# Moving the low-part subtraction of the three-way bf16 split of B and C from the Pool engine to the Vector engine in a bidirectional Mamba plus MoE block

A Trainium2 kernel in raw Bass, reviewed for correctness before it was run.

## The reference

~~~python
import numpy as np
import jax
import jax.numpy as jnp
def _softmax(x, axis=-1):
    return jax.nn.softmax(x, axis=axis)
def _gelu(x):
    return jax.nn.gelu(x, approximate=True)
def _silu(x):
    return jax.nn.silu(x)
def _sigmoid(x):
    return jax.nn.sigmoid(x)
def _layernorm(x, axis=-1, eps=1e-05):
    m = jnp.mean(x, axis=axis, keepdims=True)
    v = jnp.var(x, axis=axis, keepdims=True)
    return (x - m) / jnp.sqrt(v + eps)
def _scatter_add(tgt, idx, src, axis=0):
    return tgt.at[idx].add(src)
def _segment_sum(src, seg, n):
    return jax.ops.segment_sum(src, seg, n)
kernel_name = 'mk_recurrent_d1_jaxref_r4_5c5fb3'
def setup_inputs(seed: int=0):
    np.random.seed(seed)
    _w = jnp.asarray
    def _L0_attn_setup():
        import jax, jax.numpy as jnp
        import numpy as np
        D_INNER, D_STATE, DT_RANK = (256, 16, 32)
        def _selective_scan(x, x_proj_w, dt_proj_w, dt_proj_b, A_log, Dp):
            A = -jnp.exp(A_log)
            dbc = jnp.einsum('bld,nd->bln', x, x_proj_w)
            delta, Bm, Cm = jnp.split(dbc, [DT_RANK, DT_RANK + D_STATE], axis=-1)
            delta = jax.nn.softplus(jnp.einsum('blr,dr->bld', delta, dt_proj_w) + dt_proj_b)
            deltaA = jnp.exp(delta[..., None] * A)
            BX = delta[..., None] * Bm[:, :, None, :] * x[..., None]
            def comb(e1, e2):
                a1, b1 = e1
                a2, b2 = e2
                return (a2 * a1, a2 * b1 + b2)
            _, hs = jax.lax.associative_scan(comb, (deltaA, BX), axis=1)
            y = jnp.einsum('blds,bls->bld', hs, Cm)
            return y + Dp * x
        key = jax.random.key(seed)
        ks = jax.random.split(key, 12)
        B, L = (4, 512)
        A_row = jnp.log(jnp.arange(1, D_STATE + 1, dtype=jnp.float32))
        A_log = jnp.tile(A_row[None, :], (D_INNER, 1))
        s = 0.02
        return {'x': jax.random.normal(ks[0], (B, L, D_INNER), jnp.float32), 'x_proj_w': jax.random.normal(ks[1], (DT_RANK + 2 * D_STATE, D_INNER), jnp.float32) * s, 'dt_proj_w': jax.random.normal(ks[2], (D_INNER, DT_RANK), jnp.float32) * DT_RANK ** (-0.5), 'dt_proj_b': jax.random.normal(ks[3], (D_INNER,), jnp.float32) * 0.1 - 4.0, 'A_log': A_log, 'D': jnp.ones((D_INNER,), jnp.float32), 'x_proj_b_w': jax.random.normal(ks[4], (DT_RANK + 2 * D_STATE, D_INNER), jnp.float32) * s, 'dt_proj_b_w': jax.random.normal(ks[5], (D_INNER, DT_RANK), jnp.float32) * DT_RANK ** (-0.5), 'dt_proj_b_b': jax.random.normal(ks[6], (D_INNER,), jnp.float32) * 0.1 - 4.0, 'A_b_log': A_log, 'D_b': jnp.ones((D_INNER,), jnp.float32)}
    _L0_attn_in = _L0_attn_setup()
    def _L0_ffn_setup():
        import jax, jax.numpy as jnp
        import numpy as np
        B, S, H = (8, 1024, 256)
        NAV = 128
        E = 8
        F = 2 * H
        key = jax.random.key(seed)
        ks = jax.random.split(key, 12)
        def w(k, shape, fan_in):
            return jax.random.normal(k, shape, dtype=jnp.float32) / np.sqrt(fan_in)
        return {'hidden_states': jax.random.normal(ks[0], (B, S, H), dtype=jnp.float32), 'Wp1': w(ks[1], (H, NAV), H), 'bp1': jnp.zeros((NAV,), jnp.float32), 'Wp2': w(ks[2], (NAV, E), NAV), 'bp2': jnp.zeros((E,), jnp.float32), 'W1': w(ks[3], (E, H, F), H), 'b1': jnp.zeros((E, F), jnp.float32), 'W2': w(ks[4], (E, F, H), F), 'b2': jnp.zeros((E, H), jnp.float32), 'Wo': w(ks[5], (H, H), H), 'bo': jnp.zeros((H,), jnp.float32)}
    _L0_ffn_in = _L0_ffn_setup()
    _d = {'L0_attn_x': _L0_attn_in['x'], 'L0_attn_x_proj_w': _L0_attn_in['x_proj_w'], 'L0_attn_dt_proj_w': _L0_attn_in['dt_proj_w'], 'L0_attn_dt_proj_b': _L0_attn_in['dt_proj_b'], 'L0_attn_A_log': _L0_attn_in['A_log'], 'L0_attn_D': _L0_attn_in['D'], 'L0_attn_x_proj_b_w': _L0_attn_in['x_proj_b_w'], 'L0_attn_dt_proj_b_w': _L0_attn_in['dt_proj_b_w'], 'L0_attn_dt_proj_b_b': _L0_attn_in['dt_proj_b_b'], 'L0_attn_A_b_log': _L0_attn_in['A_b_log'], 'L0_attn_D_b': _L0_attn_in['D_b'], 'L0_ffn_Wp1': _L0_ffn_in['Wp1'], 'L0_ffn_bp1': _L0_ffn_in['bp1'], 'L0_ffn_Wp2': _L0_ffn_in['Wp2'], 'L0_ffn_bp2': _L0_ffn_in['bp2'], 'L0_ffn_W1': _L0_ffn_in['W1'], 'L0_ffn_b1': _L0_ffn_in['b1'], 'L0_ffn_W2': _L0_ffn_in['W2'], 'L0_ffn_b2': _L0_ffn_in['b2'], 'L0_ffn_Wo': _L0_ffn_in['Wo'], 'L0_ffn_bo': _L0_ffn_in['bo']}
    _x0 = _d['L0_attn_x']
    _d['L0_attn_x'] = jax.random.normal(jax.random.fold_in(jax.random.key(seed), 1), (32, 512, 256), dtype=_x0.dtype)
    del _x0
    return _d
def reference(L0_attn_x, L0_attn_x_proj_w, L0_attn_dt_proj_w, L0_attn_dt_proj_b, L0_attn_A_log, L0_attn_D, L0_attn_x_proj_b_w, L0_attn_dt_proj_b_w, L0_attn_dt_proj_b_b, L0_attn_A_b_log, L0_attn_D_b, L0_ffn_Wp1, L0_ffn_bp1, L0_ffn_Wp2, L0_ffn_bp2, L0_ffn_W1, L0_ffn_b1, L0_ffn_W2, L0_ffn_b2, L0_ffn_Wo, L0_ffn_bo):
    def _L0_attn_ref(x, x_proj_w, dt_proj_w, dt_proj_b, A_log, D, x_proj_b_w, dt_proj_b_w, dt_proj_b_b, A_b_log, D_b):
        import jax, jax.numpy as jnp
        import numpy as np
        D_INNER, D_STATE, DT_RANK = (256, 16, 32)
        def _selective_scan(x, x_proj_w, dt_proj_w, dt_proj_b, A_log, Dp):
            A = -jnp.exp(A_log)
            dbc = jnp.einsum('bld,nd->bln', x, x_proj_w)
            delta, Bm, Cm = jnp.split(dbc, [DT_RANK, DT_RANK + D_STATE], axis=-1)
            delta = jax.nn.softplus(jnp.einsum('blr,dr->bld', delta, dt_proj_w) + dt_proj_b)
            deltaA = jnp.exp(delta[..., None] * A)
            BX = delta[..., None] * Bm[:, :, None, :] * x[..., None]
            def comb(e1, e2):
                a1, b1 = e1
                a2, b2 = e2
                return (a2 * a1, a2 * b1 + b2)
            _, hs = jax.lax.associative_scan(comb, (deltaA, BX), axis=1)
            y = jnp.einsum('blds,bls->bld', hs, Cm)
            return y + Dp * x
        y = _selective_scan(x, x_proj_w, dt_proj_w, dt_proj_b, A_log, D)
        xb = x[:, ::-1]
        yb = _selective_scan(xb, x_proj_b_w, dt_proj_b_w, dt_proj_b_b, A_b_log, D_b)
        return y + yb[:, ::-1]
    def _L0_ffn_ref(hidden_states, Wp1, bp1, Wp2, bp2, W1, b1, W2, b2, Wo, bo):
        import jax, jax.numpy as jnp
        import numpy as np
        B, S, H = (8, 1024, 256)
        NAV = 128
        E = 8
        F = 2 * H
        last = hidden_states[:, -1, :]
        logits = jax.nn.gelu(last @ Wp1 + bp1, approximate=False) @ Wp2 + bp2
        action_probs = jax.nn.softmax(logits, axis=-1)
        sel = jnp.argmax(action_probs, axis=-1)
        w1 = W1[sel]
        w2 = W2[sel]
        h = jax.nn.gelu(jnp.einsum('bsh,bhf->bsf', hidden_states, w1) + b1[sel][:, None, :], approximate=False)
        reasoned = jnp.einsum('bsf,bfh->bsh', h, w2) + b2[sel][:, None, :]
        out = reasoned @ Wo + bo
        return hidden_states + 0.3 * out
    x = L0_attn_x
    xn = _layernorm(x, axis=-1)
    s = _L0_attn_ref(xn, L0_attn_x_proj_w, L0_attn_dt_proj_w, L0_attn_dt_proj_b, L0_attn_A_log, L0_attn_D, L0_attn_x_proj_b_w, L0_attn_dt_proj_b_w, L0_attn_dt_proj_b_b, L0_attn_A_b_log, L0_attn_D_b)
    g = _silu(_L0_ffn_ref(xn, L0_ffn_Wp1, L0_ffn_bp1, L0_ffn_Wp2, L0_ffn_bp2, L0_ffn_W1, L0_ffn_b1, L0_ffn_W2, L0_ffn_b2, L0_ffn_Wo, L0_ffn_bo))
    x = x + s * g
    return x
_drawn_inputs = setup_inputs
def setup_inputs(seed=0):
    import zlib
    import numpy as np
    out = dict(_drawn_inputs(seed))
    spreads = {'L0_attn_D': (1.0, 0.2),
     'L0_attn_D_b': (1.0, 0.2),
     'L0_ffn_bp1': (0.0, 0.1),
     'L0_ffn_bp2': (0.0, 0.1),
     'L0_ffn_b1': (0.0, 0.774),
     'L0_ffn_b2': (0.0, 0.505),
     'L0_ffn_bo': (0.0, 0.496)}
    factors = {'L0_attn_x_proj_w': 8.0,
     'L0_attn_dt_proj_w': 8.0,
     'L0_attn_dt_proj_b': 8.0,
     'L0_attn_A_log': 8.0,
     'L0_attn_x_proj_b_w': 8.0,
     'L0_attn_dt_proj_b_w': 8.0,
     'L0_attn_dt_proj_b_b': 8.0,
     'L0_attn_A_b_log': 8.0}
    for name, (base, spread) in spreads.items():
        noise = np.random.default_rng([zlib.crc32(name.encode()), seed]).standard_normal(out[name].shape)
        drawn = base * np.exp(spread * noise) if base else spread * noise
        out[name] = jnp.asarray(drawn.astype(out[name].dtype))
    for name, factor in factors.items():
        out[name] = (out[name] * factor).astype(out[name].dtype)
    return out
~~~

## The kernel before

This version failed with a data race:

~~~text
RaceCondition: Serialization hazard (Pool instruction with Q7 core 4 reading SBUF partitions 64-79 then Pool instruction with Q7 core 0 reading SBUF partitions 64-79): the earlier instruction is Pool instruction #22 and engine Pool is only synchronized with Pool instructions through #20 when the current instruction issues; two Q7 cores both reading, or both writing, the same 16 SBUF partitions at the same time can corrupt data and hang the Pool engine (seen on trn2 hardware). Make the Pool engine wait for the earlier instruction's completion before it issues the current one.
Earlier instruction:
I-347 :  PL TensorTensor wait:S[scan_done]>=14 out=[dt.float32@bx_set+2048:[[4096, 128], [1, 1024]]] in=[dt.float32@dx_set:[[4096, 128], [1, 1024]], dt.float32@b_sb_set+1024:[[2048, 128], [0, 2], [1, 512]]] op=AluOpType.mult  update:S[bx_done]++1
Current instruction:
I-349 :  PL TensorTensor wait:S[mid_done]>=6 out=[dt.bfloat16@bc3_set+132096:[[2048, 32], [1, 512]]] in=[dt.float32@rest_set+65536:[[1024, 32], [1, 512]], dt.bfloat16@mid_set+65536:[[1024, 32], [1, 512]]] op=AluOpType.subtract  update:S[lo_done]++1
~~~

~~~python
import concourse.bass as bass
from concourse import mybir
from contextlib import ExitStack
def mamba_moe_block(nc, x, xw_f, dtw_f, dtb_f, alog_f, d_f, xw_b, dtw_b, dtb_b, alog_b, d_b,
                    wp1, bp1, wp2, bp2, w1, b1, w2, b2, wo, bo, out):
    f32, bf16, u32 = mybir.dt.float32, mybir.dt.bfloat16, mybir.dt.uint32
    ALU, ACT = mybir.AluOpType, mybir.ActivationFunctionType
    NB, T, D = x.shape
    P = 128
    DT = D // P
    C = T // P
    N = alog_f.shape[1]
    R = dtw_f.shape[1]
    NE, _, F = w1.shape
    FT = F // P
    H = P // 2
    STEPS = 2 * N
    UNITS = 17
    RING = 4
    AHEAD = 3
    EPS = 1e-5
    ctx = ExitStack()
    with ctx:
        def sb(name, shape, dt=f32):
            return ctx.enter_context(nc.sbuf_tensor(name, shape, dt))
        def pb(name):
            return ctx.enter_context(nc.psum_tensor(name, [P, T], f32))
        def sem(name):
            return ctx.enter_context(nc.semaphore(name))
        ident = sb("ident", [P, P])
        ident2 = sb("ident2", [P, H])
        sel3a = sb("sel3a", [96, 32])
        sel3 = sb("sel3", [96, 32])
        selector = sb("selector", [96, 32, P], bf16)
        ones_row = sb("ones_row", [1, P])
        eps = sb("eps", [P, 1])
        xw_raw = sb("xw_raw", [P, D])
        dtw_raw = sb("dtw_raw", [P, DT, 2 * R])
        wx_delta = sb("wx_delta", [P, DT, 2 * R])
        wx_bc = sb("wx_bc", [P, 2, DT, 96])
        dtw = sb("dtw", [2 * R, DT, P])
        dtb = sb("dtb", [P, 2, DT])
        alog = sb("alog", [P, 2, DT, N])
        rate = sb("rate", [P, 2, DT, N])
        dskip = sb("dskip", [P, 2, DT])
        dsum = sb("dsum", [P, DT])
        diag_d = sb("diag_d", [P, DT, H])
        wo_sb = sb("wo_sb", [P, DT, D])
        bo_row = sb("bo_row", [1, D])
        xl = sb("xl", [NB, D])
        xl_stats = sb("xl_stats", [NB, 6])
        xl_mv = sb("xl_mv", [NB, 2])
        xl_ln = sb("xl_ln", [NB, 1])
        xl_rs = sb("xl_rs", [NB, 1])
        xl_shift = sb("xl_shift", [NB, 1])
        xnl = sb("xnl", [NB, D])
        xlT = sb("xlT", [P, DT, NB])
        wp1_sb = sb("wp1_sb", [P, DT, P])
        bp1_sb = sb("bp1_sb", [P, 1])
        wp2_sb = sb("wp2_sb", [P, NE])
        bp2_row = sb("bp2_row", [1, NE])
        hA = sb("hA", [P, NB])
        lmax = sb("lmax", [NB, 8])
        lneg = sb("lneg", [NB, 1])
        lexp = sb("lexp", [NB, NE])
        lsum = sb("lsum", [NB, 1])
        lrec = sb("lrec", [NB, 1])
        probs = sb("probs", [NB, NE])
        pmax = sb("pmax", [NB, 8])
        pidx = sb("pidx", [NB, 8], u32)
        expert_row = sb("expert_row", [1, NB], u32)
        xin = sb("xin", [P, C, D])
        stats = sb("stats", [P, C, 6])
        mv = sb("mv", [P, C, 2])
        lnv = sb("lnv", [P, C])
        rs = sb("rs", [P, C])
        shift = sb("shift", [P, C])
        xn = sb("xn", [P, C, D])
        xnT = sb("xnT", [P, DT, T])
        dpr = sb("dpr", [2 * R, T])
        bc3 = sb("bc3", [96, 2, 2, T], bf16)
        rest = sb("rest", [96, 2, T])
        mid = sb("mid", [96, 2, T], bf16)
        ex = sb("ex", [P, 2, DT, T])
        relu = sb("relu", [P, 2, DT, T])
        one_ex = sb("one_ex", [P, 2, DT, T])
        lg = sb("lg", [P, 2, DT, T])
        delta = sb("delta", [P, 2, 2, DT, T])
        dx = sb("dx", [P, 2, 2, DT, T])
        w1_sb = sb("w1_sb", [P, DT, F])
        w2_sb = sb("w2_sb", [P, FT, D])
        b1_sb = sb("b1_sb", [P, FT])
        b2_sb = sb("b2_sb", [P, DT])
        hT = sb("hT", [P, FT, T])
        rT = sb("rT", [P, DT, T])
        zz = sb("zz", [P, C, D])
        gate = sb("gate", [P, 2, C, D])
        b_sb = sb("b_sb", [P, RING, T])
        bx = sb("bx", [P, RING, DT, T])
        hs = sb("hs", [P, 2, DT, T])
        hc = sb("hc", [P, RING, DT, T])
        ysb = sb("ysb", [P, 2, T])
        xres = sb("xres", [P, C, D])
        og = sb("og", [P, C, D])
        decay = [pb("decay0"), pb("decay1")]
        cps = [pb("c0"), pb("c1")]
        bps = pb("b0")
        yps = [pb("y0"), pb("y1")]
        pf = pb("front_bank")
        s_wload, s_rload = sem("weights_loaded"), sem("router_loaded")
        s_ident0, s_ident, s_const, s_sel = (sem(n) for n in ("ident0", "ident_ready", "const_ready", "sel_ready"))
        s_wT, s_wev, s_aexp, s_rate = (sem(n) for n in ("wT_ready", "wT_copied", "a_exp", "rate_ready"))
        s_rv, s_ra, s_rp = sem("router_dve"), sem("router_act"), sem("router_pe")
        s_sel_row = sem("expert_row_ready")
        s_x, s_xr, s_w = sem("x_loaded"), sem("xres_loaded"), sem("expert_loaded")
        s_bn, s_mv, s_ln, s_rs, s_shift = (sem(n) for n in ("bn_done", "mv_done", "ln_done", "rs_done", "shift_done"))
        s_xn, s_xnT = sem("xn_done"), sem("xnT_done")
        s_pf, s_pffree = sem("front_bank_full"), sem("front_bank_free")
        s_dpr, s_hi, s_rest, s_mid, s_lo = (sem(n) for n in ("dpr_done", "hi_done", "rest_done", "mid_done", "lo_done"))
        s_abs, s_relu, s_ex, s_onex, s_lg = (sem(n) for n in ("abs_done", "relu_done", "ex_done", "onex_done", "lg_done"))
        s_corr, s_sum, s_delta, s_dx = (sem(n) for n in ("corr_done", "sum_done", "delta_done", "dx_done"))
        s_gelu, s_r, s_zz, s_gate = (sem(n) for n in ("gelu_done", "r_done", "zz_done", "gate_done"))
        s_bps, s_bsb, s_bx = sem("b_psum"), sem("b_sbuf"), sem("bx_done")
        s_decay, s_scan, s_cps, s_hc, s_red = (sem(n) for n in ("decay_done", "scan_done", "c_psum", "hc_done", "sum_states_done"))
        s_yev, s_y, s_yfree = sem("y_copied"), sem("y_tokens"), sem("y_tokens_free")
        s_yg, s_out, s_store = sem("yg_done"), sem("out_done"), sem("stored")
        def wait(eng, s, value):
            if not isinstance(value, int) or value > 0:
                eng.wait_ge(s, value)
        def rows(body):
            def run(eng):
                for par in range(2):
                    body(par, par, False)
                if NB > 4:
                    with eng.Fori(1, NB // 2 - 1) as i:
                        for par in range(2):
                            body(i * 2 + par, par, False)
                for par in range(2):
                    body(NB - 2 + par, par, par == 1)
            return run
        x_rows = x.rearrange("b (p c) d -> b p (c d)", c=C)
        out_rows = out.rearrange("b (p c) d -> b p (c d)", c=C)
        w1_v = w1.rearrange("e (k p) f -> e p k f", p=P)
        w2_v = w2.rearrange("e (k p) d -> e p k d", p=P)
        b1_v = b1.rearrange("e (k p) -> e p k", p=P)
        b2_v = b2.rearrange("e (k p) -> e p k", p=P)
        def one(view, row):
            return view[row] if isinstance(row, int) else view[bass.ds(row, 1)].squeeze(0)
        block = ctx.enter_context(nc.Block())
        @block.sync
        def _(sp):
            sp.dma_start(xl[:, :], x[:, T - 1, :]).then_inc(s_rload, 16)
            sp.dma_start(wp1_sb[:, :, :], wp1.rearrange("(k p) n -> p k n", p=P)).then_inc(s_rload, 16)
            sp.dma_start(bp1_sb[:, :], bp1.rearrange("(p a) -> p a", a=1)).then_inc(s_rload, 16)
            sp.dma_start(wp2_sb[:, :], wp2).then_inc(s_rload, 16)
            sp.dma_start(bp2_row[:, :], bp2.rearrange("(a n) -> a n", a=1)).then_inc(s_rload, 16)
            sp.dma_start(xin[:, :, :], x_rows[0].rearrange("p (c d) -> p c d", c=C)).then_inc(s_x, 16)
            for g, w in enumerate((xw_f, xw_b)):
                sp.dma_start(xw_raw[64 * g:64 * g + 64, :], w).then_inc(s_wload, 16)
            for g, w in enumerate((dtw_f, dtw_b)):
                sp.dma_start(dtw_raw[:, :, R * g:R * g + R], w.rearrange("(k p) r -> p k r", p=P)).then_inc(s_wload, 16)
            for g, (bias, al, dd) in enumerate(((dtb_f, alog_f, d_f), (dtb_b, alog_b, d_b))):
                sp.dma_start(dtb[:, g, :], bias.rearrange("(k p) -> p k", p=P), allow_slow_non_contiguous=True).then_inc(s_wload, 16)
                sp.dma_start(alog[:, g, :, :], al.rearrange("(k p) n -> p k n", p=P)).then_inc(s_wload, 16)
                sp.dma_start(dskip[:, g, :], dd.rearrange("(k p) -> p k", p=P), allow_slow_non_contiguous=True).then_inc(s_wload, 16)
            sp.dma_start(wo_sb[:, :, :], wo.rearrange("(k p) n -> p k n", p=P)).then_inc(s_wload, 16)
            sp.dma_start(bo_row[:, :], bo.rearrange("(a n) -> a n", a=1)).then_inc(s_wload, 16)
            sp.wait_ge(s_rv, 10)
            sp.dma_start(expert_row[:, :], pidx[:, 0:1], allow_slow_non_contiguous=True).then_inc(s_sel_row, 16)
            sp.wait_ge(s_sel_row, 16)
            def load_expert(row):
                wait(sp, s_r, row * 2)
                sel = sp.value_load(expert_row[0:1, row:row + 1] if isinstance(row, int) else expert_row[0:1, bass.ds(row, 1)],
                                    min_val=0, max_val=NE - 1)
                sp.dma_start(w1_sb[:, :, :], one(w1_v, sel)).then_inc(s_w, 16)
                sp.dma_start(w2_sb[:, :, :], one(w2_v, sel)).then_inc(s_w, 16)
                sp.dma_start(b1_sb[:, :], one(b1_v, sel), allow_slow_non_contiguous=True).then_inc(s_w, 16)
                sp.dma_start(b2_sb[:, :], one(b2_v, sel), allow_slow_non_contiguous=True).then_inc(s_w, 16)
            def load_x(row):
                wait(sp, s_xn, row * C)
                sp.dma_start(xin[:, :, :].rearrange("p c d -> p (c d)"), one(x_rows, row)).then_inc(s_x, 16)
            def store(row):
                wait(sp, s_out, row + 1)
                sp.dma_start(one(out_rows, row), og[:, :, :].rearrange("p c d -> p (c d)")).then_inc(s_store, 16)
            def load_residual(row):
                wait(sp, s_out, row)
                sp.dma_start(xres[:, :, :].rearrange("p c d -> p (c d)"), one(x_rows, row)).then_inc(s_xr, 16)
            load_expert(0)
            def body(row, par, last):
                if not last:
                    load_x(row + 1)
                    load_expert(row + 1)
                if isinstance(row, int) and row == 0:
                    load_residual(row)
                else:
                    store(row - 1)
                    load_residual(row)
            rows(body)(sp)
            store(NB - 1)
            sp.wait_ge(s_store, 16 * NB)
        @block.gpsimd
        def _(pool):
            nc.gpsimd.memset(ident[:, :], 0.0).then_inc(s_ident0, 1)
            nc.gpsimd.memset(ones_row[:, :], 1.0).then_inc(s_const, 1)
            nc.gpsimd.memset(eps[:, :], EPS).then_inc(s_const, 1)
            pool.wait_ge(s_ident0, 1)
            nc.gpsimd.affine_select(out=ident[:, :], in_=ident[:, :], compare_op=ALU.not_equal, fill=1.0, base=0,
                                    pattern=[[-1, P]], channel_multiplier=1).then_inc(s_ident, 1)
            def low_part(row, par, g):
                pool.wait_ge(s_mid, row * 4 + 2 * g + 2)
                nc.gpsimd.tensor_tensor(bc3[64:96, par, g, :], rest[64:96, g, :], mid[64:96, g, :],
                                        ALU.subtract).then_inc(s_lo, 1)
            def times_b(row, par, s):
                g = s // N
                pool.wait_ge(s_bsb, row * STEPS + s + 1)
                if s % N == 0:
                    pool.wait_ge(s_dx, row * 2 + g + 1)
                wait(pool, s_scan, row * 2 * STEPS + 2 * (s - RING) + 2)
                nc.gpsimd.tensor_tensor(bx[:, s % RING, :, :], dx[:, par, g, :, :],
                                        b_sb[:, s % RING, :].unsqueeze(1).broadcast_to([P, DT, T]),
                                        ALU.mult).then_inc(s_bx, 1)
            for g in range(2):
                low_part(0, 0, g)
            def body(row, par, last):
                for s in range(STEPS):
                    times_b(row, par, s)
                    if not last and s in (10, 12):
                        low_part(row + 1, 1 - par, (s - 10) // 2)
            rows(body)(pool)
        @block.scalar
        def _(act):
            A = nc.scalar.activation
            act.wait_ge(s_wload, 12 * 16)
            A(rate[:, :, :, :].rearrange("p a k n -> p (a k n)"), alog[:, :, :, :].rearrange("p a k n -> p (a k n)"),
              ACT.Exp).then_inc(s_aexp, 1)
            act.wait_ge(s_const, 2)
            act.wait_ge(s_rv, 2)
            A(xl_ln[:, :], xl_mv[:, 1:2], ACT.Ln, bias=eps[0:NB, :]).then_inc(s_ra, 1)
            act.wait_ge(s_ra, 1)
            A(xl_rs[:, :], xl_ln[:, :], ACT.Exp, scale=-0.5).then_inc(s_ra, 1)
            act.wait_ge(s_rv, 3)
            A(xnl[:, :], xl[:, :], ACT.Identity, scale=xl_rs[:, :], bias=xl_shift[:, :]).then_inc(s_ra, 1)
            act.wait_ge(s_rp, 2)
            A(hA[:, :], pf[:, 256:256 + NB], ACT.Gelu, bias=bp1_sb[:, :]).then_inc(s_ra, 1)
            act.wait_ge(s_rv, 6)
            A(lexp[:, :], pf[0:NB, 384:384 + NE], ACT.Exp, bias=lneg[:, :], accum_out=lsum[:, :]).then_inc(s_ra, 1)
            def normalise_scale(row):
                act.wait_ge(s_mv, row * C + C)
                wait(act, s_shift, row)
                A(lnv[:, :], mv[:, :, 1], ACT.Ln, bias=eps[:, :]).then_inc(s_ln, 1)
                act.wait_ge(s_ln, row + 1)
                A(rs[:, :], lnv[:, :], ACT.Exp, scale=-0.5).then_inc(s_rs, 1)
            def normalise(row):
                act.wait_ge(s_shift, row + 1)
                wait(act, s_zz, row * 2)
                for c in range(C):
                    A(xn[:, c, :], xin[:, c, :], ACT.Identity, scale=rs[:, c:c + 1], bias=shift[:, c:c + 1]).then_inc(s_xn, 1)
            def copy_xnT(row, k):
                act.wait_ge(s_pf, row * UNITS + k + 1)
                if k == 0:
                    wait(act, s_red, (row - 1) * STEPS + 1)
                    wait(act, s_dx, row * 2)
                A(xnT[:, k, :].rearrange("p (q c) -> p c q", c=C), pf[:, :].rearrange("p (c q) -> p c q", c=C),
                  ACT.Copy).then_inc(s_xnT, 1)
                act.wait_ge(s_xnT, row * 2 + k + 1)
                act.sem_inc(s_pffree, 1)
            def copy_delta_low(row):
                act.wait_ge(s_pf, row * UNITS + 3)
                A(dpr[:, :], pf[0:2 * R, :], ACT.Copy).then_inc(s_pffree, 1)
            def high_part(row, par, g):
                act.wait_ge(s_pf, row * UNITS + 4 + g)
                wait(act, s_bps, (row - 1) * STEPS)
                A(bc3[:, par, g, :], pf[0:96, :], ACT.Copy).then_inc(s_hi, 1)
            def middle_part(row, par, g):
                act.wait_ge(s_rest, row * 2 + g + 1)
                A(bc3[32:64, par, g, :], rest[32:64, g, :], ACT.Copy).then_inc(s_mid, 1)
                wait(act, s_lo, row * 2 - 1 + g)
                A(mid[64:96, g, :], rest[64:96, g, :], ACT.Copy).then_inc(s_mid, 1)
            def absolute(row, q):
                g, k = q // DT, q % DT
                act.wait_ge(s_pf, row * UNITS + 6 + q)
                wait(act, s_corr, (row - 1) * 2 + g + 1)
                A(ex[:, g, k, :], pf[:, :], ACT.Abs, bias=dtb[:, g, k:k + 1]).then_inc(s_abs, 1)
                wait(act, s_delta, (row - 1) * 2 + g + 1)
                A(relu[:, g, k, :], pf[:, :], ACT.Relu, bias=dtb[:, g, k:k + 1]).then_inc(s_pffree, 1)
            def exp_abs(row, g):
                act.wait_ge(s_abs, row * 4 + 2 * g + 2)
                A(ex[:, g, :, :], ex[:, g, :, :], ACT.Exp, scale=-1.0).then_inc(s_ex, 1)
            def one_plus(row, g):
                act.wait_ge(s_ex, row * 2 + g + 1)
                wait(act, s_sum, (row - 1) * 2 + g + 1)
                A(one_ex[:, g, :, :], ex[:, g, :, :], ACT.Copy, bias=1.0).then_inc(s_onex, 1)
            def log_one_plus(row, g):
                wait(act, s_delta, (row - 1) * 2 + g + 1)
                act.wait_ge(s_onex, row * 2 + g + 1)
                A(lg[:, g, :, :], one_ex[:, g, :, :], ACT.Ln).then_inc(s_lg, 1)
            def gelu(row, j):
                act.wait_ge(s_pf, row * UNITS + 10 + j)
                act.wait_ge(s_w, row * 64 + 64)
                A(hT[:, j, :], pf[:, :], ACT.Gelu, bias=b1_sb[:, j:j + 1]).then_inc(s_pffree, 1)
            def reasoned(row, k):
                act.wait_ge(s_pf, row * UNITS + 14 + k)
                A(rT[:, k, :], pf[:, :], ACT.Identity, bias=b2_sb[:, k:k + 1]).then_inc(s_r, 1)
                act.wait_ge(s_r, row * 2 + k + 1)
                act.sem_inc(s_pffree, 1)
            def silu(row, par):
                act.wait_ge(s_zz, row * 2 + 2)
                wait(act, s_yg, (row - 1) * 2)
                A(gate[:, par, :, :], zz[:, :, :], ACT.Silu).then_inc(s_gate, 1)
            def front(row, par, s):
                if s == 1:
                    normalise_scale(row)
                if s == 2:
                    normalise(row)
                if s in (4, 5):
                    copy_xnT(row, s - 4)
                if s == 7:
                    copy_delta_low(row)
                if s in (8, 10):
                    high_part(row, par, (s - 8) // 2)
                if s in (9, 11):
                    middle_part(row, par, (s - 9) // 2)
                if s in (12, 13):
                    absolute(row, s - 12)
                if s == 14:
                    exp_abs(row, 0)
                if s == 15:
                    one_plus(row, 0)
                if s == 16:
                    log_one_plus(row, 0)
                if s in (17, 18):
                    absolute(row, s - 15)
                if s == 19:
                    exp_abs(row, 1)
                if s == 20:
                    one_plus(row, 1)
                if s == 21:
                    log_one_plus(row, 1)
                if s in (23, 24, 25, 26):
                    gelu(row, s - 23)
                if s in (28, 29):
                    reasoned(row, s - 28)
                if s == 31:
                    silu(row, par)
            def copy_b(row, s):
                act.wait_ge(s_bps, row * STEPS + s + 1)
                wait(act, s_bx, row * STEPS + s - RING + 1)
                A(b_sb[:, s % RING, :], bps[:, :], ACT.Copy).then_inc(s_bsb, 1)
            def copy_y(row):
                act.wait_ge(s_red, row * STEPS + STEPS)
                wait(act, s_y, row * 2)
                for k in range(2):
                    A(ysb[:, k, :], yps[k][:, :], ACT.Copy).then_inc(s_yev, 1)
            for s in range(STEPS):
                front(0, 0, s)
            for s in range(AHEAD - 1):
                copy_b(0, s)
            def body(row, par, last):
                for s in range(STEPS):
                    g, n = s // N, s % N
                    for k in range(DT):
                        if n == 0:
                            act.wait_ge(s_delta, row * 2 + g + 1)
                        wait(act, s_scan, row * 2 * STEPS + 2 * (s - 1) + k + 1)
                        A(decay[k][:, :], delta[:, par, g, k, :], ACT.Exp, scale=rate[:, g, k, n:n + 1]).then_inc(s_decay, 1)
                    if s + AHEAD - 1 < STEPS:
                        copy_b(row, s + AHEAD - 1)
                    elif not last:
                        copy_b(row + 1, s + AHEAD - 1 - STEPS)
                    if s == 1 and not (isinstance(row, int) and row == 0):
                        copy_y(row - 1)
                    if not last:
                        front(row + 1, 1 - par, s)
            act.wait_ge(s_rate, 1)
            rows(body)(act)
            copy_y(NB - 1)
        @block.vector
        def _(dve):
            V = nc.vector
            dve.wait_ge(s_ident, 1)
            V.tensor_tensor(ident2[:, :], ident[:, 0:H], ident[:, H:P], ALU.add).then_inc(s_sel, 1)
            V.tensor_tensor(sel3a[:, :], ident[0:96, 0:32], ident[0:96, 32:64], ALU.add).then_inc(s_sel, 1)
            dve.wait_ge(s_sel, 2)
            V.tensor_tensor(sel3[:, :], sel3a[:, :], ident[0:96, 64:96], ALU.add).then_inc(s_sel, 1)
            dve.wait_ge(s_sel, 3)
            V.tensor_copy(selector[:, :, :], sel3[:, :].unsqueeze(2).broadcast_to([96, 32, P])).then_inc(s_sel, 1)
            dve.wait_ge(s_rload, 5 * 16)
            V.bn_stats(xl_stats[:, :], xl[:, :]).then_inc(s_rv, 1)
            dve.wait_ge(s_rv, 1)
            V.bn_aggr(xl_mv[:, :], xl_stats[:, :]).then_inc(s_rv, 1)
            dve.wait_ge(s_ra, 2)
            V.scalar_tensor_tensor(xl_shift[:, :], xl_mv[:, 0:1], -1.0, xl_rs[:, :], ALU.mult, ALU.mult).then_inc(s_rv, 1)
            dve.wait_ge(s_rp, 1)
            V.tensor_copy(xlT[:, :, :], pf[:, 0:DT * NB].rearrange("p (k b) -> p k b", k=DT)).then_inc(s_rv, 1)
            dve.wait_ge(s_rp, 3)
            V.max(lmax[:, :], pf[0:NB, 384:384 + NE]).then_inc(s_rv, 1)
            dve.wait_ge(s_rv, 5)
            V.tensor_scalar(lneg[:, :], lmax[:, 0:1], -1.0, None, ALU.mult).then_inc(s_rv, 1)
            dve.wait_ge(s_ra, 5)
            V.reciprocal(lrec[:, :], lsum[:, :]).then_inc(s_rv, 1)
            dve.wait_ge(s_rv, 7)
            V.tensor_scalar(probs[:, :], lexp[:, :], lrec[:, 0:1], None, ALU.mult).then_inc(s_rv, 1)
            dve.wait_ge(s_rv, 8)
            V.max(pmax[:, :], probs[:, :]).then_inc(s_rv, 1)
            dve.wait_ge(s_rv, 9)
            V.max_index(pidx[:, :], pmax[:, :], probs[:, :]).then_inc(s_rv, 1)
            dve.wait_ge(s_wT, 1)
            wT = pf[:, 0:2 * P].rearrange("p (k g m) -> p k g m", k=DT, g=2)
            for g in range(2):
                V.tensor_copy(wx_delta[:, :, R * g:R * g + R], wT[:, :, g, 0:R]).then_inc(s_wev, 1)
                for k in range(DT):
                    V.tensor_copy(wx_bc[:, g, k, :].rearrange("p (a m) -> p a m", a=3),
                                  wT[:, k, g, R:64].unsqueeze(1).broadcast_to([P, 3, 32])).then_inc(s_wev, 1)
            V.tensor_copy(dtw[:, :, :], pf[0:2 * R, 2 * P:4 * P].rearrange("r (k m) -> r k m", k=DT)).then_inc(s_wev, 1)
            V.tensor_tensor(dsum[:, :], dskip[:, 0, :], dskip[:, 1, :], ALU.add).then_inc(s_wev, 1)
            dve.wait_ge(s_wev, 8)
            for k in range(DT):
                V.tensor_scalar(diag_d[:, k, :], ident2[:, :], dsum[:, k:k + 1], None, ALU.mult).then_inc(s_wev, 1)
            dve.wait_ge(s_aexp, 1)
            V.tensor_scalar(rate[:, :, :, :].rearrange("p a k n -> p (a k n)"), rate[:, :, :, :].rearrange("p a k n -> p (a k n)"),
                            -1.0, None, ALU.mult).then_inc(s_rate, 1)
            def mean_variance(row):
                dve.wait_ge(s_x, row * 16 + 16)
                wait(dve, s_shift, row)
                for c in range(C):
                    V.bn_stats(stats[:, c, :], xin[:, c, :]).then_inc(s_bn, 1)
                for c in range(C):
                    dve.wait_ge(s_bn, row * C + c + 1)
                    V.bn_aggr(mv[:, c, :], stats[:, c, :]).then_inc(s_mv, 1)
            def shift_of(row):
                dve.wait_ge(s_rs, row + 1)
                wait(dve, s_xn, row * C)
                V.scalar_tensor_tensor(shift[:, :], mv[:, :, 0], -1.0, rs[:, :], ALU.mult, ALU.mult).then_inc(s_shift, 1)
            def rest_of(row, par, g):
                dve.wait_ge(s_hi, row * 2 + g + 1)
                wait(dve, s_lo, (row - 1) * 2 + g + 1)
                V.tensor_tensor(rest[:, g, :], pf[0:96, :], bc3[:, par, g, :], ALU.subtract).then_inc(s_rest, 1)
                dve.wait_ge(s_rest, row * 2 + g + 1)
                dve.sem_inc(s_pffree, 1)
            def correction(row, g):
                dve.wait_ge(s_lg, row * 2 + g + 1)
                V.scalar_tensor_tensor(one_ex[:, g, :, :], one_ex[:, g, :, :], 1.0, ex[:, g, :, :],
                                       ALU.subtract, ALU.subtract).then_inc(s_corr, 1)
            def log1p(row, g):
                dve.wait_ge(s_corr, row * 2 + g + 1)
                V.tensor_tensor(lg[:, g, :, :], lg[:, g, :, :], one_ex[:, g, :, :], ALU.subtract).then_inc(s_sum, 1)
            def step_size(row, par, g):
                dve.wait_ge(s_sum, row * 2 + g + 1)
                dve.wait_ge(s_pffree, row * UNITS + 7 + 2 * g)
                wait(dve, s_decay, (row - 1) * 2 * STEPS)
                V.tensor_tensor(delta[:, par, g, :, :], lg[:, g, :, :], relu[:, g, :, :], ALU.add).then_inc(s_delta, 1)
            def step_x(row, par, g):
                dve.wait_ge(s_delta, row * 2 + g + 1)
                dve.wait_ge(s_xnT, row * 2 + 2)
                wait(dve, s_bx, (row - 1) * STEPS)
                V.tensor_tensor(dx[:, par, g, :, :], delta[:, par, g, :, :], xnT[:, :, :], ALU.mult).then_inc(s_dx, 1)
            def gate_input(row, v):
                dve.wait_ge(s_pf, row * UNITS + 16 + v)
                if v == 0:
                    wait(dve, s_gate, row)
                V.scalar_tensor_tensor(zz[:, 2 * v:2 * v + 2, :], pf[:, :].rearrange("p (c d) -> p c d", c=2), 0.3,
                                       xn[:, 2 * v:2 * v + 2, :], ALU.mult, ALU.add).then_inc(s_zz, 1)
                dve.wait_ge(s_zz, row * 2 + v + 1)
                dve.sem_inc(s_pffree, 1)
            def front(row, par, s):
                if s == 0:
                    mean_variance(row)
                if s == 1:
                    shift_of(row)
                if s in (8, 10):
                    rest_of(row, par, (s - 8) // 2)
                for g, at in ((0, 16), (1, 21)):
                    if s == at + 1:
                        correction(row, g)
                    if s == at + 2:
                        log1p(row, g)
                    if s == at + 3:
                        step_size(row, par, g)
                    if s == at + 4:
                        step_x(row, par, g)
                if s in (29, 30):
                    gate_input(row, s - 29)
            def output(row, par, v):
                dve.wait_ge(s_y, row * 2 + v + 1)
                dve.wait_ge(s_gate, row + 1)
                wait(dve, s_store, row * 16)
                V.tensor_tensor(og[:, 2 * v:2 * v + 2, :], yps_tok(v), gate[:, par, 2 * v:2 * v + 2, :], ALU.mult).then_inc(s_yg, 1)
                dve.wait_ge(s_yg, row * 2 + v + 1)
                dve.sem_inc(s_yfree, 1)
            def yps_tok(v):
                return pf[:, :].rearrange("p (c d) -> p c d", c=2)
            def residual(row):
                dve.wait_ge(s_yg, row * 2 + 2)
                dve.wait_ge(s_xr, row * 16 + 16)
                V.tensor_tensor(og[:, :, :], og[:, :, :], xres[:, :, :], ALU.add).then_inc(s_out, 1)
            def times_c(row, s):
                dve.wait_ge(s_scan, row * 2 * STEPS + 2 * s + 2)
                dve.wait_ge(s_cps, row * STEPS + s + 1)
                wait(dve, s_red, row * STEPS + s - RING + 1)
                V.tensor_tensor(hc[:, s % RING, :, :], hs[:, s % 2, :, :],
                                cps[s % 2][:, :].unsqueeze(1).broadcast_to([P, DT, T]), ALU.mult).then_inc(s_hc, 1)
            def scan(row, s, k):
                g = s // N
                u = slice(None) if g == 0 else slice(None, None, -1)
                dve.wait_ge(s_bx, row * STEPS + s + 1)
                dve.wait_ge(s_decay, row * 2 * STEPS + 2 * s + k + 1)
                wait(dve, s_hc, row * STEPS + s - 1)
                V.tensor_tensor_scan(hs[:, s % 2, k, u], decay[k][:, u], bx[:, s % RING, k, u], 0.0,
                                     ALU.mult, ALU.add).then_inc(s_scan, 1)
            for s in range(STEPS):
                front(0, 0, s)
            def body(row, par, last):
                for s in range(STEPS):
                    scan(row, s, 0)
                    if s:
                        times_c(row, s - 1)
                    scan(row, s, 1)
                    if not (isinstance(row, int) and row == 0):
                        if s in (3, 4):
                            output(row - 1, 1 - par, s - 3)
                        if s == 5:
                            residual(row - 1)
                    if not last:
                        front(row + 1, 1 - par, s)
                times_c(row, STEPS - 1)
            rows(body)(dve)
            for v in range(2):
                output(NB - 1, 1, v)
            residual(NB - 1)
        @block.tensor
        def _(pe):
            M = nc.tensor.matmul
            pe.wait_ge(s_ident, 1)
            pe.wait_ge(s_ra, 3)
            for k in range(DT):
                ins = nc.tensor.transpose(pf[:, k * NB:(k + 1) * NB], xnl[:, k * P:(k + 1) * P], ident[0:NB, 0:NB])
            ins.then_inc(s_rp, 1)
            pe.wait_ge(s_rv, 4)
            for k in range(DT):
                ins = M(pf[:, 256:256 + NB], wp1_sb[:, k, :], xlT[:, k, :], start=(k == 0), stop=(k == DT - 1))
            ins.then_inc(s_rp, 1)
            pe.wait_ge(s_ra, 4)
            M(pf[0:NB, 384:384 + NE], hA[:, :], wp2_sb[:, :], start=True, stop=False)
            M(pf[0:NB, 384:384 + NE], ones_row[:, 0:NB], bp2_row[:, :], start=False, stop=True).then_inc(s_rp, 1)
            pe.wait_ge(s_wload, 12 * 16)
            pe.wait_ge(s_ra, 5)
            for k in range(DT):
                nc.tensor.transpose(pf[:, k * P:(k + 1) * P], xw_raw[:, k * P:(k + 1) * P], ident[:, :])
            for k in range(DT):
                ins = nc.tensor.transpose(pf[0:2 * R, (2 + k) * P:(3 + k) * P], dtw_raw[:, k, :], ident[:, :])
            ins.then_inc(s_wT, 1)
            pe.wait_ge(s_wev, 10)
            pe.wait_ge(s_sel, 4)
            def unit(row, u):
                wait(pe, s_pffree, row * UNITS + u)
                if u == 0:
                    wait(pe, s_yfree, (row - 1) * 2)
            def transpose_xn(row, k):
                unit(row, k)
                for c in range(C):
                    pe.wait_ge(s_xn, row * C + C)
                    ins = nc.tensor.transpose(pf[:, c * P:(c + 1) * P], xn[:, c, k * P:(k + 1) * P], ident[:, :])
                ins.then_inc(s_pf, 1)
            def project_delta(row):
                unit(row, 2)
                pe.wait_ge(s_xnT, row * 2 + 2)
                for k in range(DT):
                    ins = M(pf[0:2 * R, :], wx_delta[:, k, :], xnT[:, k, :], start=(k == 0), stop=(k == DT - 1))
                ins.then_inc(s_pf, 1)
            def project_bc(row, g):
                unit(row, 3 + g)
                for k in range(DT):
                    ins = M(pf[0:96, :], wx_bc[:, g, k, :], xnT[:, k, :], start=(k == 0), stop=(k == DT - 1))
                ins.then_inc(s_pf, 1)
            def expand_delta(row, q):
                g, k = q // DT, q % DT
                unit(row, 5 + q)
                M(pf[:, :], dtw[R * g:R * g + R, k, :], dpr[R * g:R * g + R, :], start=True, stop=True).then_inc(s_pf, 1)
            def ffn_in(row, j):
                unit(row, 9 + j)
                pe.wait_ge(s_w, row * 64 + 64)
                for k in range(DT):
                    ins = M(pf[:, :], w1_sb[:, k, j * P:(j + 1) * P], xnT[:, k, :], start=(k == 0), stop=(k == DT - 1))
                ins.then_inc(s_pf, 1)
            def ffn_out(row, m):
                unit(row, 13 + m)
                for j in range(FT):
                    ins = M(pf[:, :], w2_sb[:, j, m * P:(m + 1) * P], hT[:, j, :], start=(j == 0), stop=(j == FT - 1))
                ins.then_inc(s_pf, 1)
            def ffn_final(row, v):
                unit(row, 15 + v)
                for h in range(2):
                    c, to = 2 * v + h, pf[:, h * D:(h + 1) * D]
                    for k in range(DT):
                        M(to, rT[:, k, :].rearrange("p (q c) -> p c q", c=C)[:, c, :], wo_sb[:, k, :], start=(k == 0), stop=False)
                    ins = M(to, ones_row[:, :], bo_row[:, :], start=False, stop=True)
                ins.then_inc(s_pf, 1)
            def front(row, s):
                if s in (3, 4):
                    transpose_xn(row, s - 3)
                if s == 6:
                    project_delta(row)
                if s in (7, 9):
                    project_bc(row, (s - 7) // 2)
                if s in (11, 12):
                    expand_delta(row, s - 11)
                if s in (16, 17):
                    expand_delta(row, s - 14)
                if s in (22, 23, 24, 25):
                    ffn_in(row, s - 22)
                if s in (27, 28):
                    ffn_out(row, s - 27)
                if s in (29, 30):
                    ffn_final(row, s - 29)
            def broadcast_b(row, par, s):
                wait(pe, s_bsb, row * STEPS + s)
                if s == 0:
                    pe.wait_ge(s_lo, row * 2 + 2)
                g, n = s // N, s % N
                M(bps[:, :], selector[:, n, :], bc3[:, par, g, :], start=True, stop=True).then_inc(s_bps, 1)
            def broadcast_c(row, par, s):
                wait(pe, s_hc, row * STEPS + s - 1)
                g, n = s // N, s % N
                M(cps[s % 2][:, :], selector[:, N + n, :], bc3[:, par, g, :], start=True, stop=True).then_inc(s_cps, 1)
            def skip_term(row):
                wait(pe, s_yev, row * 2)
                for k in range(DT):
                    for i in range(2):
                        M(yps[i][H * k:H * k + H, :], diag_d[H * i:H * i + H, k, :], xnT[H * i:H * i + H, k, :],
                          start=True, stop=False, skip_group_check=True)
            def add_state(row, s):
                pe.wait_ge(s_hc, row * STEPS + s + 1)
                for k in range(DT):
                    for i in range(2):
                        ins = M(yps[i][H * k:H * k + H, :], ident2[H * i:H * i + H, :], hc[H * i:H * i + H, s % RING, k, :],
                                start=False, stop=(s == STEPS - 1), skip_group_check=True)
                ins.then_inc(s_red, 1)
            def tokens_of_y(row, v):
                wait(pe, s_yfree, row * 2 + v)
                pe.wait_ge(s_pffree, (row + 2) * UNITS) if not (isinstance(row, int) and row == NB - 1) else pe.wait_ge(s_pffree, NB * UNITS)
                pe.wait_ge(s_yev, row * 2 + 2)
                for h in range(2):
                    for i in range(2):
                        to = pf[:, h * D:(h + 1) * D].rearrange("p (k a m) -> p a k m", k=DT, a=2)[:, i]
                        ins = nc.tensor.transpose(to, ysb[:, i, :].rearrange("p (q c) -> p c q", c=C)[:, 2 * v + h, :], ident[:, :])
                ins.then_inc(s_y, 1)
            for s in range(STEPS):
                front(0, s)
            for s in range(AHEAD):
                broadcast_b(0, 0, s)
            broadcast_c(0, 0, 0)
            def body(row, par, last):
                for s in range(STEPS):
                    if s == 0:
                        skip_term(row)
                    if s + 1 < STEPS:
                        broadcast_c(row, par, s + 1)
                    elif not last:
                        broadcast_c(row + 1, 1 - par, 0)
                    if s + AHEAD < STEPS:
                        broadcast_b(row, par, s + AHEAD)
                    elif not last:
                        broadcast_b(row + 1, 1 - par, s + AHEAD - STEPS)
                    if s in (1, 2) and not (isinstance(row, int) and row == 0):
                        tokens_of_y(row - 1, s - 1)
                    if not last:
                        front(row + 1, s)
                    add_state(row, s)
            rows(body)(pe)
            for v in range(2):
                tokens_of_y(NB - 1, v)
_INS = ["L0_attn_x", "L0_attn_x_proj_w", "L0_attn_dt_proj_w", "L0_attn_dt_proj_b", "L0_attn_A_log", "L0_attn_D",
        "L0_attn_x_proj_b_w", "L0_attn_dt_proj_b_w", "L0_attn_dt_proj_b_b", "L0_attn_A_b_log", "L0_attn_D_b",
        "L0_ffn_Wp1", "L0_ffn_bp1", "L0_ffn_Wp2", "L0_ffn_bp2", "L0_ffn_W1", "L0_ffn_b1", "L0_ffn_W2", "L0_ffn_b2",
        "L0_ffn_Wo", "L0_ffn_bo"]
def kernel(**inputs):
    import numpy as _np
    import concourse.bacc as _bacc
    from concourse.bass_utils import run_bass_kernel_spmd as _run
    nc = _bacc.Bacc("TRN2", target_bir_lowering=False, num_devices=1)
    arrays, args = {}, []
    for name in _INS:
        a = _np.ascontiguousarray(inputs[name])
        arrays[f"in_{name}_dram"] = a
        args.append(nc.dram_tensor(f"in_{name}_dram", a.shape, mybir.dt.from_np(a.dtype), kind="ExternalInput").ap())
    out = nc.dram_tensor("out_0_dram", inputs["L0_attn_x"].shape, mybir.dt.float32, kind="ExternalOutput").ap()
    mamba_moe_block(nc, *args, out)
    r = _run(nc, [arrays], core_ids=[0])
    return r.results[0]["out_0_dram"]
~~~

## The change

The kernel computes a layer norm, a two-direction selective scan and an expert FFN gate for 32 rows. While one row is scanned over 32 states, the next row's front end runs interleaved with it, and every engine is synchronised by hand with counting semaphores. B and C are split into high, middle and low bf16 parts so that a selector matmul can broadcast them at nearly fp32 accuracy. The change issues the low part, `rest - mid` on partitions 64-95, from the Vector engine at front steps 10 and 12. Pool then runs only full-width `times_b` products in its loop, and its Q7 cores never serve each other's partitions.

~~~diff
--- before.py
+++ after.py
@@ -205,12 +205,8 @@
             nc.gpsimd.memset(eps[:, :], EPS).then_inc(s_const, 1)
             pool.wait_ge(s_ident0, 1)
             nc.gpsimd.affine_select(out=ident[:, :], in_=ident[:, :], compare_op=ALU.not_equal, fill=1.0, base=0,
                                     pattern=[[-1, P]], channel_multiplier=1).then_inc(s_ident, 1)
-            def low_part(row, par, g):
-                pool.wait_ge(s_mid, row * 4 + 2 * g + 2)
-                nc.gpsimd.tensor_tensor(bc3[64:96, par, g, :], rest[64:96, g, :], mid[64:96, g, :],
-                                        ALU.subtract).then_inc(s_lo, 1)
             def times_b(row, par, s):
                 g = s // N
                 pool.wait_ge(s_bsb, row * STEPS + s + 1)
                 if s % N == 0:
@@ -218,15 +214,11 @@
                 wait(pool, s_scan, row * 2 * STEPS + 2 * (s - RING) + 2)
                 nc.gpsimd.tensor_tensor(bx[:, s % RING, :, :], dx[:, par, g, :, :],
                                         b_sb[:, s % RING, :].unsqueeze(1).broadcast_to([P, DT, T]),
                                         ALU.mult).then_inc(s_bx, 1)
-            for g in range(2):
-                low_part(0, 0, g)
             def body(row, par, last):
                 for s in range(STEPS):
                     times_b(row, par, s)
-                    if not last and s in (10, 12):
-                        low_part(row + 1, 1 - par, (s - 10) // 2)
             rows(body)(pool)
         @block.scalar
         def _(act):
             A = nc.scalar.activation
@@ -436,8 +428,12 @@
                 wait(dve, s_lo, (row - 1) * 2 + g + 1)
                 V.tensor_tensor(rest[:, g, :], pf[0:96, :], bc3[:, par, g, :], ALU.subtract).then_inc(s_rest, 1)
                 dve.wait_ge(s_rest, row * 2 + g + 1)
                 dve.sem_inc(s_pffree, 1)
+            def low_part(row, par, g):
+                dve.wait_ge(s_mid, row * 4 + 2 * g + 2)
+                V.tensor_tensor(bc3[64:96, par, g, :], rest[64:96, g, :], mid[64:96, g, :],
+                                ALU.subtract).then_inc(s_lo, 1)
             def correction(row, g):
                 dve.wait_ge(s_lg, row * 2 + g + 1)
                 V.scalar_tensor_tensor(one_ex[:, g, :, :], one_ex[:, g, :, :], 1.0, ex[:, g, :, :],
                                        ALU.subtract, ALU.subtract).then_inc(s_corr, 1)
@@ -468,8 +464,10 @@
                 if s == 1:
                     shift_of(row)
                 if s in (8, 10):
                     rest_of(row, par, (s - 8) // 2)
+                if s in (10, 12):
+                    low_part(row, par, (s - 10) // 2)
                 for g, at in ((0, 16), (1, 21)):
                     if s == at + 1:
                         correction(row, g)
                     if s == at + 2:
~~~

## The check

The check is the build for the chip, then a run in the instruction-level simulator with its race detector on. The run must end, and the outputs must be finite and agree with the reference within bounds. The ways it can end:

A. it passes
B. a data race: two accesses to the same memory (SBUF, PSUM or DRAM) that nothing orders, a PSUM bank conflict among them
C. a semaphore race: a wait that different increments can meet, or an increment or clear that is not ordered with a wait and can change what the wait sees
D. deadlock or hang: instructions wait on each other for ever, whether the build finds the cycle, the simulator stops, or the run times out
E. NaN or inf turns up in an output or on the way
F. wrong values: finite, but they differ from the reference by more than the check allows
G. a read of memory that was never written or still holds another tile's data, or an access out of bounds
H. the build refuses the kernel: no space, an operand or instruction that the hardware rules do not allow, or a check of the builder such as low-precision accumulation
I. the chip stops the program with an error

## The review, before the run

**The moved instruction.** `low_part` waits `s_mid >= row*4 + 2*g + 2`, which covers both ACT copies of `middle_part`.
- `rest` was written by the same engine, which already waited on `s_rest`.
- The overwrite of `bc3[64:96]` follows `s_hi` and the completed `rest_of`.
- Reuse of `mid` is held by `wait(act, s_lo, row * 2 - 1 + g)`. Reuse of `rest` is held by the `s_lo` wait in `rest_of`.
- PE reads `bc3` after `s_lo >= row*2 + 2`. `broadcast_b(row+1, 0)` is issued at step 29, before `broadcast_c(row+1, 0)` at step 31, so C is covered too.
- Both SBUF inputs start at partition 64, in one quadrant. The mixed f32/bf16 inputs match `rest_of`.

**Order at the new place.** DVE step 10 needs ACT's middle part from step 9, and DVE step 12 needs the one from step 11. ACT step 11 needs scan 10 and `rest_of` from DVE step 10, and `broadcast_b(13)` from PE step 10. No cycle arises here, in row 0's prologue or in the loop.

**Pool.** Its loop now holds only 128-partition products, so the reported Q7 hazard is gone.

**Banks and rings, found safe.**
- `pf`: each refill waits on `s_pffree`, and ACT's read precedes DVE's through `s_hi`.
- `decay`: rewritten only after `s_scan`. `cps`: after `s_hc` of two steps back. `bps`: after `s_bsb`.
- `b_sb`, `bx` and `hc`, four deep, are held by `s_bx`, `s_scan` and `s_red`.
- Expert weights are reloaded after `s_r >= 2*row`.

**Row 0's body.** Walking steps 10 to 31 with `front(1, s)` shows every wait met. At its end `s_bps` is 3 + 29 + 3 = 35: three from the prologue, B(0,3..31), then B(1,0..2).

**The row boundary.** This is the place that deserves the least trust. The earlier run stopped at about step 10 of row 0, so it never got this far.

PE enters row 1 with `skip_term(1)`, whose first line is `wait(pe, s_yev, row * 2)`, that is `s_yev >= 2`. Only `copy_y` raises `s_yev`, twice per call. `copy_y(0)` stands in ACT's row-1 body at `s == 1`. Just before it, ACT runs `copy_b(row, s + AHEAD - 1)`, which is `copy_b(1, 3)`. That waits `s_bps >= 1*32 + 3 + 1 = 36`.

The 36th increment comes from `broadcast_b(1, par, 3)`. PE issues it at row 1, `s = 0`, through `s + AHEAD`, after `skip_term(1)` in the same in-order stream.

So PE waits for `s_yev` 0 → 2, which needs ACT past `copy_b(1, 3)`. ACT waits for `s_bps` 35 → 36, which needs PE past `skip_term(1)`. Row 0 escapes because its `s_yev` wait is for 0 and is dropped.

The other engines cannot break the cycle, since none of them increments either semaphore:
- DVE stops at `shift_of(2)`, waiting for `s_rs >= 3` from ACT.
- Pool stops at `times_b(1, 3)`, needing `copy_b(1, 3)`.
- SP stops at `store(0)`, waiting for `s_out >= 1`.

Issuing `copy_y` before that `copy_b`, or `skip_term` after `broadcast_b(row, 3)`, would break the cycle. As written, row 1 cannot proceed.

**Could something fail earlier?** Every row-0 and front-1 hazard examined is ordered. `s_pffree` is raised by both ACT and DVE, but its increments are serialised by the single bank. `bc3` and `selector` are filled on all 96 partitions they use, and `wx_bc` in all its 96 columns. The steep rates only drive `Exp` to 0, so no NaN is expected before the stall.

Chances: A 2%, B 4%, C 1%, D 90%, E 0.5%, F 1%, G 0.5%, H 1%, I 0%.
Forecast: D.

## The result

The version deadlocked.

~~~text
DeadlockException: Deadlock detected!
simulate(): machine quiescent with 40 timeline(s) still parked — deadlock:
  core 0 I-156: parked on SemWait { wait: SyncWait { sync_type: semaphore, id: 156, ant_name: Some("out_done"), wait_mode: sem_ge_imm, wait_value: Some(1), wait_reg: None }, receive_overhead_ns: 0 }
  core 0 I-1607: parked on SemWait { wait: SyncWait { sync_type: semaphore, id: 144, ant_name: Some("b_psum"), wait_mode: sem_ge_imm, wait_value: Some(36), wait_reg: None }, receive_overhead_ns: 4 }
  core 0 I-419: parked on SemWait { wait: SyncWait { sync_type: semaphore, id: 145, ant_name: Some("b_sbuf"), wait_mode: sem_ge_imm, wait_value: Some(36), wait_reg: None }, receive_overhead_ns: 8 }
  core 0 I-4238: parked on SemWait { wait: SyncWait { sync_type: semaphore, id: 120, ant_name: Some("rs_done"), wait_mode: sem_ge_imm, wait_value: Some(3), wait_reg: None }, receive_overhead_ns: 11 }
  core 0 I-7439: parked on DeviceAcquire { device: Engine { engine: PE, component: WAIT_STAGE }, role: OTHER, parts: DeviceParts { mask: 65535, mode: 0 } }
  core 0 I-7439: parked on SemWait { wait: SyncWait { sync_type: semaphore, id: 152, ant_name: Some("y_copied"), wait_mode: sem_ge_imm, wait_value: Some(2), wait_reg: None }, receive_overhead_ns: 29 }
  core 0 I-7440: parked on DeviceAcquire { device: Engine { engine: PE, component: WAIT_STAGE }, role: OTHER, parts: DeviceParts { mask: 65535, mode: 0 } }
  core 0 I-7441: parked on DeviceAcquire { device: Engine { engine: PE, component: WAIT_STAGE }, role: OTHER, parts: DeviceParts { mask: 65535, mode: 0 } }
  core 0 I-7442: parked on DeviceAcquire { device: Engine { engine: PE, component: WAIT_STAGE }, role: OTHER, parts: DeviceParts { mask: 65535, mode: 0 } }
  core 0 I-7444: parked on DeviceAcquire { device: Engine { engine: PE, component: WAIT_STAGE }, role: OTHER, parts: DeviceParts { mask: 65535, mode: 0 } }
  core 0 I-7446: parked on DeviceAcquire { device: Engine { engine: PE, component: WAIT_STAGE }, role: OTHER, parts: DeviceParts { mask: 65535, mode: 0 } }
  core 0 I-7448: parked on DeviceAcquire { device: Engine { engine: PE, component: WAIT_STAGE }, role: OTHER, parts: DeviceParts { mask: 65535, mode: 0 } }
  core 0 I-7449: parked on DeviceAcquire { device: Engine { engine: PE, component: WAIT_STAGE }, role: OTHER, parts: DeviceParts { mask: 65535, mode: 0 } }
  core 0 I-7451: parked on DeviceAcquire { device: Engine { engine: PE, component: ISSUE_QUEUE }, role: OTHER, parts: DeviceParts { mask: 65535, mode: 0 } }
  Core 0: ACT waits for PE, PE waits for ACT.
[cut]
~~~

## The repair

A later version passed the same check. Against the failing version:

~~~diff
--- before.py
+++ after.py
@@ -355,12 +355,12 @@
                             act.wait_ge(s_delta, row * 2 + g + 1)
                         wait(act, s_scan, row * 2 * STEPS + 2 * (s - 1) + k + 1)
                         A(decay[k][:, :], delta[:, par, g, k, :], ACT.Exp, scale=rate[:, g, k, n:n + 1]).then_inc(s_decay, 1)
+                    if s == 1 and not (isinstance(row, int) and row == 0):
+                        copy_y(row - 1)
                     if s + AHEAD - 1 < STEPS:
                         copy_b(row, s + AHEAD - 1)
                     elif not last:
                         copy_b(row + 1, s + AHEAD - 1 - STEPS)
-                    if s == 1 and not (isinstance(row, int) and row == 0):
-                        copy_y(row - 1)
                     if not last:
                         front(row + 1, 1 - par, s)
             act.wait_ge(s_rate, 1)
@@ -649,8 +649,6 @@
             broadcast_c(0, 0, 0)
             def body(row, par, last):
                 for s in range(STEPS):
-                    if s == 0:
-                        skip_term(row)
                     if s + 1 < STEPS:
                         broadcast_c(row, par, s + 1)
                     elif not last:
@@ -663,6 +661,8 @@
                         tokens_of_y(row - 1, s - 1)
                     if not last:
                         front(row + 1, s)
+                    if s == 0:
+                        skip_term(row)
                     add_state(row, s)
             rows(body)(pe)
             for v in range(2):
~~~

## Which parts matter

Each of these was run through the same check:

- only the part of the repair at lines 358 to 358 (from `if s + AHEAD - 1 < STEPS:`) of the failing version: failed with a data race ("PsumBankConflict: PSUM bank conflict (core 0): Activation READ(y0) and the earlier PE WRITE(y0) both use PSUM bank 5, partitions 0-31, and nothing orders them: the earlier instruction is PE instruction #309 and engine Activation is only synchronized with PE instructions through #308. Two engines may not access one 2048-byte PSUM bank within the same 32-partition quadrant at the same time, reads included and whether or not their bytes overlap (here partitions 0-63 on PE and 0-127 on Activation): the bank is one single-ported RAM per partition and the hard")
- only the part of the repair at lines 362 to 363 (from `if s == 1 and not (isinstance(row, int) and row == 0):`) of the failing version: deadlocked, as before
- only the part of the repair at lines 666 to 666 (from `add_state(row, s)`) of the failing version: deadlocked, as before
- the repair without its part at lines 358 to 358 (from `if s + AHEAD - 1 < STEPS:`) of the failing version: deadlocked, as before
- the repair without its part at lines 362 to 363 (from `if s == 1 and not (isinstance(row, int) and row == 0):`) of the failing version: failed with a data race ("RaceCondition: Single-core race (core 0) / WRITE(ysb) without proper synchronization with prior op WRITE(ysb) which is Activation instruction #182, but this WRITE is only synchronized with Activation instructions through #179. / Prior Instruction I-1607 : ACT Activation wait:S[sum_states_done]>=32 out=[dt.float32@ysb_set:[[1024, 128], [1, 512]]] in=[dt.float32@y0_set:[[512, 128], [1, 512]], 0, 1, 0] func=ActivationFunctionType.Copy  update:S[y_copied]++1")
- the repair without its part at lines 652 to 653 (from `if s == 0:`) of the failing version: passed the check

## Why

The cycle lies at the boundary between row 0 and row 1, in lines the diff does not touch. The move of `low_part` to the Vector engine did not create it. The version before has the same ACT and PE lines, but its Pool race ended the run in row 0: `scan_done>=14` is `2 * (s - RING) + 2` at `s = 10`.

**PE order, row 1, `s = 0`.** First comes `skip_term(1)`, whose first line is `wait(pe, s_yev, row * 2)`, so it needs 2. After it come `broadcast_c(1, 1)` and `broadcast_b(1, 3)`.

**ACT order, row 1, `s = 1`.** The two decay exponentials come first. Then comes `copy_b(row, s + AHEAD - 1)`, which is `copy_b(1, 3)`, waiting for `s_bps >= 32 + 3 + 1 = 36`. Only after it comes `copy_y(row - 1)`, the only source of `s_yev`.

**Counts.** At the end of row 0 PE has raised `s_bps` 3 + 29 + 3 = 35 times. The 36th increment belongs to `broadcast_b(1, 3)`, which stands behind `skip_term(1)`. `s_yev` is still 0, because row 0 makes no `copy_y` call. PE therefore waits for ACT's `copy_y(0)`, and ACT waits for PE's `broadcast_b(1, 3)`. In row 0 the `s_yev` wait is for 0, and the helper drops it.

The tool's parked waits match:
- `b_psum` 36 is `copy_b(1, 3)`.
- `y_copied` 2 is `skip_term(1)`.
- `b_sbuf` 36 is Pool's `times_b(1, 3)`.
- `rs_done` 3 is DVE's `shift_of(2)`.
- `out_done` 1 is SP's `store(0)`.

The last three are victims. The tool's closing line names ACT and PE.

**What the repair does.** Moving `copy_y(row - 1)` ahead of `copy_b` cures the cycle. `copy_y(0)` needs only `s_red >= 32`, raised by the last `add_state` of row 0, which PE issues before `skip_term(1)`. No wait is weakened.

The move needs both its halves:
- With the early call added and the late one kept, the deadlock goes, but `copy_y` runs twice. With `skip_term` at its old place the second call is ordered after `skip_term(1)` through the wait of `copy_b(1, 3)` for `broadcast_b(1, 3)`, PE instruction #308. It reads `y0` while the next PE instruction, #309, the first matmul of `add_state(1, 0)`, may already be writing it: the PSUM bank conflict.
- With the whole PE move added as well, the second call rewrites `ysb` with nothing ordering it after the first: the `WRITE(ysb)` race.
- With the late call deleted and no early one, no `copy_y` is left in the row loop. `s_yev` then never reaches 2, and both such runs deadlocked.

The PE half is not shown to be needed. Without the deletion at `if s == 0:`, `skip_term` runs at the old place and again after `front`, and the check passed. So the old place is harmless once `copy_y` is early. The second call only writes the same products again with `start=True` before `add_state(row, 0)`. Adding that second call alone left the deadlock.

**What stays open.** The whole ACT move with PE untouched was not run, although the passing variant strongly suggests it suffices. The whole PE move with ACT untouched was not run either. By the code it should also break the cycle, since `broadcast_b(1, 3)` would precede `skip_term(1)`. That the version before would have deadlocked without its race follows from the code and was not run.

## On a chip

Yes, by the code a chip would hang too: ACT and PE each run an in-order stream and each waits on a semaphore that only the other's later instruction raises. The Trainium skill's page "Debugging Trainium Hangs" lists an unsatisfiable set of semaphore waits among the usual causes of a kernel hang and describes the execute timeout that follows. No chip run is shown.

## The review in hindsight

The review was right in letter, cause and stopping points. The deciding step was to go past the changed lines and past the point where the earlier run had ended: "The earlier run stopped at about step 10 of row 0, so it never got this far." It then laid out both streams at row 1 and counted `s_bps` to 35 against a wait for 36. It also noted that row 0 hides the problem because its `s_yev` wait is for 0 and is dropped.

Its predicted stops for Pool, DVE and SP agree with `b_sbuf` 36, `rs_done` 3 and `out_done` 1.

It offered two remedies as equals: `copy_y` before that `copy_b`, or `skip_term` after `broadcast_b(row, 3)`. The runs back the first, since the version with the early `copy_y` and `skip_term` still also at its old place passed. The second was never run alone. This is no flaw in the forecast.

## What to carry to other kernels

When an earlier run stopped early on another fault, treat everything after that point as unchecked, even where the diff leaves it alone. In software-pipelined loops with hand-written semaphores, walk the first boundary between two iterations: waits of the form `row * k` are empty on the first trip and become real on the second. For each such wait, find the instruction that raises the semaphore and read what its engine must pass before it. When a call is moved, check that the old one is gone: here a doubled `copy_y` turned the deadlock into races, while a doubled `skip_term` passed once `copy_y` had been moved.
